# A change to a kernel

A Trainium2 kernel in raw Bass. Each change is traced through the code before it is run; then its result is given, and at the end why.

## The inputs

From the reference program:

~~~python
kernel_name = 'mk_seq_preln_d1_jaxref_r4_07a966'
~~~

The reference program's inputs, by name, type and shape:

~~~text
L0_attn_x: float32 [4, 512, 512]
L0_attn_Wq: float32 [512, 512]
L0_attn_bq: float32 [512]
L0_attn_Bq: float32 [16, 512]
L0_attn_Aq: float32 [512, 16]
L0_attn_Wk: float32 [512, 512]
L0_attn_bk: float32 [512]
L0_attn_Bk: float32 [16, 512]
L0_attn_Ak: float32 [512, 16]
L0_attn_Wv: float32 [512, 512]
L0_attn_bv: float32 [512]
L0_attn_Bv: float32 [16, 512]
L0_attn_Av: float32 [512, 16]
L0_attn_Wo: float32 [512, 512]
L0_attn_bo: float32 [512]
L0_attn_Bo: float32 [16, 512]
L0_attn_Ao: float32 [512, 16]
L0_ffn_w_gate: float32 [512, 2048]
L0_ffn_w_up: float32 [512, 2048]
L0_ffn_w_down: float32 [2048, 512]
~~~

## The kernel

This version passes the check below. Parts that the changes do not touch are left out, as marked.

~~~python
from contextlib import ExitStack
import concourse.bass as bass
import concourse.mybir as mybir
P = 128
F32 = mybir.dt.float32
F32R = mybir.dt.float32r
BF16 = mybir.dt.bfloat16
ALU = mybir.AluOpType
ACT = mybir.ActivationFunctionType
AX = mybir.AxisListType
BATCHES, L, D = 4, 512, 512
HEADS, HD, RANK = 16, 32, 16
FF = 2048
KT = D // P
TT = L // P
KK = L // P
GH = P // HD
GROUPS = HEADS // GH
NT = BATCHES * TT
J = 4
SB = FF // (J * P)
LORA = 8.0 / RANK
SCALE = HD ** -0.5
EPS = 1e-5
STACK = 3 * HD
UNITS = KK * GH
LAST = BATCHES - 1
PJ_LN, PJ_V, PJ_O = TT, TT, TT
AT_LN = 0
AT_Q0 = AT_LN + PJ_LN
AT_V = AT_Q0 + 2
AT_Q1 = AT_V + PJ_V
AT_Q = (AT_Q0, AT_Q1, AT_Q1 + 2)
PJ_START = AT_Q1 + 4
PJ_BODY = 2 * GROUPS + PJ_LN + PJ_V + PJ_O
STACK_DMAS = 16 * 3 * GH
M_AFTER = [0, 0] + [1] * 12 + [2, 2]
LN_AFTER = {1: 1, 8: 2, 10: 3}
def pj_use(what, slot=0):
    if what in ("q", "k"):
        return (0, 6, 8, 10)[slot] + (what == "k")
    return {"ln": 2, "v": 12, "o": 16}[what]
def block_kernel(nc, x, wqkvo, lora_b, lora_a, bias_cols, bo_rows, w_gu, w_down, out):
    x2_dram = nc.dram_tensor("x2_dram", [NT, P, D], F32, kind="Internal").ap()
# ... lines 45 to 49 left out
    with ExitStack() as ctx:
        def sb(name, at_kb, shape, dt=F32):
            return nc.alloc_sbuf_tensor_at(name, [P] + shape, dt, offset=start + int(at_kb * 1024))
        def sem(name):
            return ctx.enter_context(nc.semaphore(name))
        w_hi = [sb(f"w_hi_{n}", 16 * i, [KT, D], F32R) for i, n in enumerate("qkvo")]
        w_lo = [sb(f"w_lo_{n}", 16 * i + 8, [KT, D], F32R) for i, n in enumerate("qkvo")]
        w_raw = [sb(f"w_raw_{n}", 16 * i + 8, [KT, D]) for i, n in enumerate("qkvo")]
# ... lines 58 to 60 left out
        Q_HI, Q_LO, K_LO, K_HI = range(4)
        qk_parts1 = sb("qk_parts1", 128, [4, L], F32R)
        x_in = sb("x_in", 88, [2, D])
        x_res = sb("x_res", 92, [2, D])
        probs = sb("probs", 96, [2, GH, L])
        oT_hi = sb("oT_hi", 96, [GROUPS, L], F32R)
        oT_lo = sb("oT_lo", 104, [GROUPS, L], F32R)
        x_all = sb("x_all", 96, [3 * TT, D])
        p_sum = sb("p_sum", 112, [GH, L])
        v_sb = sb("v_sb", 120, [KK, D])
        o_raw = sb("o_raw", 128, [GROUPS, L])
        recip = sb("recip", 136, [L])
        bo_sb = sb("bo_sb", 138, [D])
        stacks = [sb(f"stack{g}", 140 + 16 * g, [2, GH, L], F32R) for g in range(GROUPS)]
        lora_stack = sb("lora_stack", 172, [2, 4, D], F32R)
        lora_raw = sb("lora_raw", 188, [2, 4, D])
        ident = sb("ident", 204, [P])
        row_max = sb("row_max", 204.5, [P], F32R)
        stats = sb("stats", 205, [4, 6])
        mv = sb("mv", 205.25, [NT, 2])
        rstd = sb("rstd", 205.5, [NT])
        neg_half = sb("neg_half", 205.75, [NT])
        var_eps = sb("var_eps", 206, [NT])
        neg_max = sb("neg_max", 206.25, [2, UNITS])
        bias = sb("bias", 206.5, [3, KT])
        ones = sb("ones", 206.75, [HD])
        gu_hi = sb("gu_hi", 0, [J, 2, KT * P], F32R)
        gu_lo = sb("gu_lo", 16, [J, 2, KT * P], F32R)
        gu_raw = sb("gu_raw", 16, [J, 2, KT * P])
# ... lines 90 to 108 left out
        xn2T_lo = sb("xn2T_lo", 172, [KT, NT * P], F32R)
        banks = [ctx.enter_context(nc.psum_tensor(f"bank{i}", [P, 512], F32)) for i in range(8)]
        ps_s, ps_m, ps_pj, ps_o, ps_sum = banks[0:2], banks[2:4], banks[4:6], banks[6], banks[7]
        ps_lora = [banks[i] for i in (0, 1, 6, 7, 2, 3)]
        ps_gate, ps_up, ps_y = banks[0:2], banks[2:4], banks[4:8]
        w_loaded = [sem(f"w_loaded_{n}") for n in "qkvo"]
        x_loaded = [sem(f"x_loaded{b}") for b in range(BATCHES)]
        lora_loaded, bias_loaded, bo_loaded = sem("lora_loaded"), sem("bias_loaded"), sem("bo_loaded")
        consts_ready, ident_zeroed = sem("consts_ready"), sem("ident_zeroed")
        lora_ready, lora_done = sem("lora_ready"), sem("lora_done")
        lora_zeroed, lora_hi, lora_lo = sem("lora_zeroed"), sem("lora_hi"), sem("lora_lo")
        stats_step, var_ready, rstd_ready = sem("stats_step"), sem("var_ready"), sem("rstd_ready")
        w_hi_done, w_lo_done = [[sem(f"w_{part}_done_{n}") for n in "qkvo"] for part in ("hi", "lo")]
        x_in_loaded = [sem(f"x_in_loaded{i}") for i in range(2)]
        xn_ready = sem("xn_ready")
        pj_ready, pj_done = sem("pj_ready"), sem("pj_done")
        xnT_hi_done, qk_hi_done = sem("xnT_hi_done"), sem("qk_hi_done")
# ... lines 126 to 139 left out
        x2_back = [sem(f"x2_back{c}") for c in range(BATCHES)]
        stats2_step, var2_ready, rstd2_ready = sem("stats2_step"), sem("var2_ready"), sem("rstd2_ready")
# ... lines 142 to 148 left out
        out_stored = sem("out_stored")
        def per_batch(body, eng, loop):
            body(0, True, False)
            with loop(1, LAST) as b:
                body(b, False, False)
            body(LAST, False, True)
        def per_block(step, loop):
            step(0, True, False)
            with loop(1, SB - 1) as s:
                step(s, False, False)
            step(SB - 1, False, True)
        def split_lora_lo(eng, ops, half):
            for side, copy in enumerate((2, 1)):
                eng.wait_ge(lora_hi, 2 * half + side + 1)
                if half and side:
                    eng.wait_ge(lora_lo, 3)
                rows, ms = slice(copy * HD, (copy + 1) * HD), slice(2 * half, 2 * half + 2)
                ops.tensor_tensor(lora_stack[rows, side, ms], lora_raw[rows, side, ms],
                                  lora_stack[rows, side, ms].bitcast(F32), ALU.subtract).then_inc(lora_lo, 1)
        def next_group(slot, b):
            return (slot + 1, b) if slot < GROUPS - 1 else (0, b + 1)
        def pj(b, what, slot=0, t=0):
            n = pj_use(what, slot)
            if isinstance(b, int) and b == LAST and what == "o":
                n = 2
            return PJ_START + PJ_BODY * b + n + t, (n + t) % 2
        block = ctx.enter_context(nc.Block())
        @block.sync
        def _(sp):
            sp.dma_start(x_all[:, 0:TT, :], x[:, 0:TT, :]).then_inc(x_loaded[0], 16)
            sp.wait_ge(lora_zeroed, 1)
            for copy in range(3):
                for side, factor in enumerate((lora_b, lora_a)):
                    sp.dma_start(lora_raw[copy * HD:copy * HD + RANK, side], factor).then_inc(lora_loaded, 16)
            for m in range(3):
                sp.dma_start(w_raw[m][:], wqkvo[m]).then_inc(w_loaded[m], 16)
                if m == 0:
                    sp.dma_start(bias[:], bias_cols).then_inc(bias_loaded, 16)
            for b in range(1, BATCHES - 1):
                sp.dma_start(x_all[:, b * TT:(b + 1) * TT, :], x[:, b * TT:(b + 1) * TT, :]).then_inc(x_loaded[b], 16)
            sp.dma_start(w_raw[3][:], wqkvo[3]).then_inc(w_loaded[3], 16)
            sp.wait_ge(xn_ready, TT)
            sp.dma_start(x_all[:, 0:TT, :], x[:, LAST * TT:, :]).then_inc(x_loaded[LAST], 16)
            sp.dma_start(bo_sb[:], bo_rows).then_inc(bo_loaded, 16)
            def held(value):
                return value if isinstance(value, int) else sp.snap(value)
            def stack(g, split, parts=qk_parts):
                sp.wait_ge(pj_done, split)
                for j in range(GH):
                    for row, (of_q, of_k) in enumerate(((Q_HI, K_HI), (Q_HI, K_LO), (Q_LO, K_HI))):
                        sp.dma_start(stacks[g][row * HD:(row + 1) * HD, :, j, :].bitcast(F32),
                                     parts[j * HD:(j + 1) * HD, of_q:of_k + 1:of_k - of_q, :].bitcast(F32))\
                          .then_inc(stack_loaded[g], 16)
            def load_x_in(b, t, transposed):
                at = held(((b + 1) * TT + t) * D)
                sp.wait_ge(pj_ready, transposed)
                sp.dma_start(x_in[:, t % 2, :], x_rows[:, bass.ds(at, D)]).then_inc(x_in_loaded[t % 2], 16)
            for g in range(3):
                if g == 2:
# ... lines 208 to 210 left out
            def body(b, first, last):
                for slot in range(GROUPS):
                    if not last and slot == 0:
                        for t in range(2 if first else 0, TT):
                            load_x_in(b, t, held(pj(b, "ln", 0, t - 2)[0] + 1) if t >= 2 else
                                      held(pj(b - 1, "ln", 0, t + 2)[0] + 1))
                    if slot == 0 or not last:
                        stack((slot + 3) % GROUPS, held(pj(b, "k", slot)[0] + 1))
                    if last and slot == 1:
                        sp.wait_ge(pj_ready, pj(b, "k", 0)[0] + 1)
                        for j in range(J):
                            sp.dma_start(gu_raw[:, j], w_gu[:, 0, j]).then_inc(gu_loaded[j], 16)
                        sp.dma_start(dn_raw[:], w_down[:, 0]).then_inc(dn_loaded, 16)
                        sp.wait_ge(stack_loaded[3], STACK_DMAS * BATCHES)
                        for c in range(BATCHES - 1):
                            if c == BATCHES - 2:
                                for i in range(2):
                                    sp.wait_ge(x2_stored[i], 16 * 2 * (BATCHES - 1))
                            sp.dma_start(y[:, c * TT:(c + 1) * TT, :],
                                         x2_dram[c * TT:(c + 1) * TT].rearrange("t p d -> p t d")).then_inc(x2_back[c], 16)
                for t in range(TT):
                    if t < 2:
                        at, stored = held((b * TT + t) * D), held(32 * b)
                        if not first:
                            sp.wait_ge(x2_stored[t], stored)
                        sp.dma_start(x_res[:, t, :], x_rows[:, bass.ds(at, D)]).then_inc(x_res_loaded[t], 16)
                for t in range(TT):
                    computed, at = held(pj(b, "o", 0, t)[0] + 1), held((b * TT + t) * P * D)
                    sp.wait_ge(pj_done, computed)
                    sp.dma_start(x2_flat[bass.ds(at, P * D)].rearrange("(p d) -> p d", p=P),
                                 x_res[:, t % 2, :]).then_inc(x2_stored[t % 2], 16)
                    if t < 2:
                        at, stored = held((b * TT + t + 2) * D), held(32 * b + 16)
                        sp.wait_ge(x2_stored[t], stored)
                        sp.dma_start(x_res[:, t, :], x_rows[:, bass.ds(at, D)]).then_inc(x_res_loaded[t], 16)
# ... lines 246 to 249 left out
            def block_step(s, first, last):
                if not first:
                    done, at = held(16 * s), held(s * J * D)
                    sp.wait_ge(down_ready, done)
                    sp.dma_start(dn_raw[:].rearrange("p j d -> p (j d)"), w_down_rows[:, bass.ds(at, J * D)]).then_inc(dn_loaded, 16)
                if not last:
                    for j in range(J):
                        done, at = held(16 * s + 12 + j + 1), held(((s + 1) * J + j) * 2 * KT * P)
                        sp.wait_ge(up_ready, done)
                        sp.dma_start(gu_raw[:, j].rearrange("p a n -> p (a n)"), w_gu_rows[:, bass.ds(at, 2 * KT * P)]).then_inc(gu_loaded[j], 16)
# ... lines 260 to 265 left out
        def _(pe):
            def three(dst, a_hi, a_lo, b_hi, b_lo, first, last):
                nc.tensor.matmul(dst, a_hi, b_hi, start=first, stop=False)
                nc.tensor.matmul(dst, a_hi, b_lo, start=False, stop=False)
                return nc.tensor.matmul(dst, a_lo, b_hi, start=False, stop=last)
            def pj_free(use):
                if not isinstance(use, int) or use >= 2:
                    pe.wait_ge(pj_done, use - 1)
            def project_q(m, g, use, bank, tiles=range(KT)):
                if 0 in tiles:
                    pj_free(use)
                for c in tiles:
                    last = three(ps_pj[bank][:], w_hi[m][:, c, g * P:(g + 1) * P], w_lo[m][:, c, g * P:(g + 1) * P],
                                 xnT_hi[:, c, :], xnT_lo[:, c, :], c == 0, c == KT - 1)
                if KT - 1 in tiles:
                    last.then_inc(pj_ready, 1)
            def project_v(t, use, bank):
                pj_free(use)
                for c in range(KT):
                    last = three(ps_pj[bank][:], xnT_hi[:, c, t * P:(t + 1) * P], xnT_lo[:, c, t * P:(t + 1) * P],
                                 w_hi[2][:, c, :], w_lo[2][:, c, :], c == 0, c == KT - 1)
                last.then_inc(pj_ready, 1)
            def transpose_x(t, use, bank):
                pj_free(use)
                for c in range(KT):
                    last = nc.tensor.transpose(ps_pj[bank][:, c * P:(c + 1) * P], x_in[:, t % 2, c * P:(c + 1) * P], ident[:])
                last.then_inc(pj_ready, 1)
            def maxima_tile(g, u, n):
                j, t = u // TT, u % TT
                if not isinstance(n, int) or n >= 2:
                    pe.wait_ge(m_done, n - 1)
                nc.tensor.matmul(ps_m[u % 2][:], stacks[g][0:STACK, 0, j, t * P:(t + 1) * P], stacks[g][0:STACK, 1, j, :],
                                 start=True, stop=True).then_inc(m_ready, 1)
            def transpose_max(group):
                pe.wait_ge(m_done, UNITS * (group + 1))
                if not isinstance(group, int) or group >= 2:
                    pe.wait_ge(recip_done, group - 1)
                nc.tensor.transpose(ps_sum[0:UNITS, 0:P], neg_max_of(group), ident[:]).then_inc(maxT_ready, 1)
            def neg_max_of(group):
                return neg_max[:, GPAR[0], :]
            GPAR = [0]
            def lora(uses):
                for n in uses:
                    m, c = n // KT, n % KT
                    if n >= len(ps_lora):
                        pe.wait_ge(lora_done, n - len(ps_lora) + 1)
                    pe.wait_ge(lora_lo, 2 * (m // 2 + 1))
                    nc.tensor.matmul(ps_lora[n % len(ps_lora)][:], lora_stack[0:STACK, 0, m, c * P:(c + 1) * P],
                                     lora_stack[0:STACK, 1, m, :],
                                     start=True, stop=True).then_inc(lora_ready, 1)
            lora(range(0, 6))
            pe.wait_ge(consts_ready, 3)
            for t in range(TT):
                pe.wait_ge(xn_ready, t + 1)
                transpose_x(t, AT_LN + t, (AT_LN + t) % 2)
            lora(range(6, 10))
# ... lines 322 to 421 left out
            def transpose_xn2(c):
                for t in range(TT):
                    if c == 0 and t == 0:
                        pe.wait_ge(pj_done, pj(LAST, "o", 0, TT - 1)[0] + 1)
                    if c >= 3:
                        pe.wait_ge(y_done, TT * (c - 3) + t + 1)
                    pe.wait_ge(xn2_ready, TT * c + t + 1)
                    for k in range(KT):
                        mm = nc.tensor.transpose(ps_y[t][:, k * P:(k + 1) * P], xn2[:, t, k * P:(k + 1) * P], ident[:])
                    mm.then_inc(xn2T_ready, 1)
            def down(q, s, c):
                if c == 0:
                    pe.wait_ge(ffw_lo, 5 * s + 5)
                pe.wait_ge(hT_lo_done, q + 1)
                pe.wait_ge(hT_hi_done, q + 1)
                for t in range(TT):
                    if not isinstance(q, int) or q >= 1:
                        pe.wait_ge(y_done, TT * (q - 1) + t + 1)
                    for j in range(J):
                        mm = three(ps_y[t][:], hT_hi[:, j, t * P:(t + 1) * P], hT_lo[:, j, t * P:(t + 1) * P],
                                   dn_hi[:, j, :], dn_lo[:, j, :], j == 0, j == J - 1)
                    mm.then_inc(down_ready, 1)
            transpose_xn2(0)
            def block_step(s, first, last):
                for c in range(BATCHES):
# ... lines 447 to 463 left out
                    if first and c >= 1:
                        pe.wait_ge(xn2T_done, min(TT * (c + 2), NT))
                    if c:
                        down(q - 1, s, c - 1)
                    elif not first:
                        down(q - 1, s - 1, BATCHES - 1)
            per_block(block_step, pe.Fori)
            down(NT - 1, SB - 1, BATCHES - 1)
        @block.gpsimd
        def _(pool):
            nc.gpsimd.memset(ident[:], 0.0).then_inc(ident_zeroed, 1)
            nc.gpsimd.memset(neg_half[:], -0.5).then_inc(consts_ready, 1)
            nc.gpsimd.memset(ones[:], 1.0).then_inc(consts_ready, 1)
            pool.wait_ge(ident_zeroed, 1)
            nc.gpsimd.affine_select(out=ident[:], in_=ident[:], compare_op=ALU.not_equal, fill=1.0, base=0,
                                    pattern=[[-1, P]], channel_multiplier=1).then_inc(consts_ready, 1)
            def inverse_deviation(b):
                pool.wait_ge(var_ready, b + 1)
                at = slice(b * TT, (b + 1) * TT)
                nc.gpsimd.tensor_tensor(rstd[:, at], var_eps[:, at], neg_half[:, at], ALU.pow).then_inc(rstd_ready, 1)
            def weight_lo(m):
                for c in range(KT):
                    pool.wait_ge(w_hi_done[m], c + 1)
                    nc.gpsimd.tensor_tensor(w_lo[m][:, c], w_raw[m][:, c], w_hi[m][:, c].bitcast(F32), ALU.subtract)\
                      .then_inc(w_lo_done[m], 1)
            for g in range(GROUPS):
                pool.wait_ge(consts_ready, 3 + g)
                nc.gpsimd.memset(stacks[g][STACK:STACK + 1, 1, :, :].bitcast(F32), 1.0).then_inc(consts_ready, 1)
            pool.wait_ge(consts_ready, 3 + GROUPS)
            inverse_deviation(0)
            pool.wait_ge(rstd_ready, 1)
            split_lora_lo(pool, nc.gpsimd, 1)
            pool.wait_ge(lora_lo, 4)
            weight_lo(0)
            weight_lo(2)
            inverse_deviation(1)
            inverse_deviation(2)
            weight_lo(3)
            inverse_deviation(3)
            def body(b, first, last):
                for slot in range(GROUPS):
                    group = GROUPS * b + slot
                    for kt in range(1, KK - 1):
                        for j in range(GH):
                            pool.wait_ge(exp_done, UNITS * group + GH * kt + j + 1)
                            if kt == 1:
                                if not isinstance(group, int) or group >= 1:
                                    pool.wait_ge(sum_ready, group)
                                a = probs[:, 0, j, :]
                            else:
                                pool.wait_ge(psum_added, 2 * GH * group + GH * (kt - 2) + j + 1)
                                a = p_sum[:, j, :]
                            nc.gpsimd.tensor_tensor(p_sum[:, j, :], a, probs[:, kt % 2, j, :], ALU.add).then_inc(psum_added, 1)
                if first:
                    pool.wait_ge(bo_loaded, 16)
                for t in range(TT):
                    pool.wait_ge(x_res_loaded[t % 2], 32 * b + 16 * (t // 2 + 1))
                    nc.gpsimd.tensor_tensor(x_res[:, t % 2, :], x_res[:, t % 2, :], bo_sb[:], ALU.add).then_inc(x_res_ready, 1)
            per_batch(body, pool, pool.Fori)
            def split_gu(s, j):
                pool.wait_ge(ffw_hi, 5 * s + j + 1)
                nc.gpsimd.tensor_tensor(gu_lo[:, j], gu_raw[:, j], gu_hi[:, j].bitcast(F32), ALU.subtract).then_inc(ffw_lo, 1)
            def split_dn(s):
                pool.wait_ge(ffw_hi, 5 * s + 5)
                nc.gpsimd.tensor_tensor(dn_lo[:], dn_raw[:], dn_hi[:].bitcast(F32), ALU.subtract).then_inc(ffw_lo, 1)
            def pow2(c):
                pool.wait_ge(var2_ready, c + 1)
                nc.gpsimd.tensor_tensor(rstd[:, 0:TT], var_eps[:, 0:TT], neg_half[:, 0:TT], ALU.pow).then_inc(rstd2_ready, 1)
            for j in range(J):
                split_gu(0, j)
# ... lines 534 to 537 left out
            def block_step(s, first, last):
                if not first:
                    split_dn(s)
                if not last:
                    for j in range(J):
                        split_gu(s + 1, j)
            per_block(block_step, pool.Fori)
        @block.scalar
        def _(act):
            def hi_of(dst, src, bias_col=None):
                if bias_col is None:
                    return nc.scalar.activation(dst, src, ACT.Copy)
                return nc.scalar.activation(dst, src, ACT.Identity, bias=bias_col)
            def xnT_part(t, use, bank):
                act.wait_ge(pj_ready, use + 1)
                hi_of(xnT_hi[:, :, t * P:(t + 1) * P],
                      ps_pj[bank][:].rearrange("p (c n) -> p c n", c=KT)).then_inc(xnT_hi_done, 1)
            def qk_part(m, g, use, bank, parts=qk_parts):
                act.wait_ge(pj_ready, use + 1)
                hi_of(parts[:, (Q_HI, K_HI)[m], :], ps_pj[bank][:], bias[:, m, g:g + 1]).then_inc(qk_hi_done, 1)
            def max_row(slot, group):
                act.wait_ge(maxT_ready, group + 1)
                if not isinstance(group, int) or group >= 1:
                    act.wait_ge(row_loaded, 16 * group)
                hi_of(row_max[0:UNITS, :], ps_sum[0:UNITS, 0:P]).then_inc(maxT_done, 1)
                act.wait_ge(maxT_done, group + 1)
                act.dma_start(stacks[slot][STACK:STACK + 1, 0, :, :].bitcast(F32), row_max[0:UNITS, :].bitcast(F32))\
                   .then_inc(row_loaded, 16)
            def weight_hi(m):
                for c in range(KT):
                    act.wait_ge(lora_done, KT * m + c + 1)
                    hi_of(w_hi[m][:, c], w_raw[m][:, c]).then_inc(w_hi_done[m], 1)
            act.wait_ge(lora_loaded, 16 * 6)
            for half in range(2):
                for side in range(2):
                    hi_of(lora_stack[0:STACK, side, 2 * half:2 * half + 2], lora_raw[0:STACK, side, 2 * half:2 * half + 2]).then_inc(lora_hi, 1)
            weight_hi(0)
            for t in range(TT):
                xnT_part(t, AT_LN + t, (AT_LN + t) % 2)
            weight_hi(1)
            act.wait_ge(bias_loaded, 16)
            weight_hi(2)
            qk_part(0, 0, AT_Q[0], AT_Q[0] % 2)
            qk_part(1, 0, AT_Q[0] + 1, (AT_Q[0] + 1) % 2)
            qk_part(0, 1, AT_Q[1], AT_Q[1] % 2, qk_parts1)
            qk_part(1, 1, AT_Q[1] + 1, (AT_Q[1] + 1) % 2, qk_parts1)
            max_row(0, 0)
            weight_hi(3)
            act.wait_ge(stack_loaded[0], STACK_DMAS)
            qk_part(0, 2, AT_Q[2], AT_Q[2] % 2)
            qk_part(1, 2, AT_Q[2] + 1, (AT_Q[2] + 1) % 2)
            act.wait_ge(var_ready, BATCHES)
            def body(b, first, last):
                for slot in range(GROUPS):
                    group = GROUPS * b + slot
                    nslot, nb = next_group(slot, b)
                    maxima = not (last and slot == GROUPS - 1)
                    for u in range(UNITS):
                        kt, j = u // GH, u % GH
                        n = UNITS * group + u
                        act.wait_ge(s_ready, n + 1)
                        if not (first and slot == 0 and kt < 2):
                            if j == 0:
                                act.wait_ge(pv_done, KK * group + kt - 1)
                            if kt == 1:
                                if j == 0:
                                    act.wait_ge(sum_ready, group)
                            else:
                                act.wait_ge(psum_added, 2 * GH * group + (j + 1 if kt else j + 1 - GH))
                        nc.scalar.activation(probs[:, kt % 2, j, :], ps_s[u % 2][:], ACT.Exp, scale=SCALE).then_inc(exp_done, 1)
                        if slot == 1 and not last and u in LN_AFTER:
                            xnT_part(LN_AFTER[u], *pj(b, "ln", 0, LN_AFTER[u]))
                    if maxima:
                        max_row(nslot, group + 1)
                    if slot == 0 or not last:
                        prev = (slot + 2) % GROUPS
                        act.wait_ge(stack_loaded[prev], STACK_DMAS * (b + (1 if slot < 2 else 2)))
                        qk_part(0, (slot + 3) % GROUPS, *pj(b, "q", slot))
                        qk_part(1, (slot + 3) % GROUPS, *pj(b, "k", slot))
                    if slot == 0 and not last:
                        xnT_part(0, *pj(b, "ln", 0, 0))
                    if last and slot == 2:
                        ffn_weights(0)
                act.wait_ge(o_raw_done, GROUPS * (b + 1))
                for g in range(GROUPS):
                    hi_of(oT_hi[:, g, :], o_raw[:, g, :], bias[:, 2, g:g + 1]).then_inc(oT_hi_done, 1)
            def gu_hi_part(s, j):
                act.wait_ge(gu_loaded[j], 16 * (s + 1))
                hi_of(gu_hi[:, j], gu_raw[:, j]).then_inc(ffw_hi, 1)
            def dn_hi_part(s):
                act.wait_ge(dn_loaded, 16 * (s + 1))
                hi_of(dn_hi[:], dn_raw[:]).then_inc(ffw_hi, 1)
            def ffn_weights(s):
                for j in range(J):
                    gu_hi_part(s, j)
                dn_hi_part(s)
            per_batch(body, act, act.Fori)
            def xn2T_part(c):
                for t in range(TT):
                    act.wait_ge(xn2T_ready, TT * c + t + 1)
                    hi_of(xn2T_hi[:, :, c * L + t * P:c * L + (t + 1) * P],
                          ps_y[t][:].rearrange("p (c n) -> p c n", c=KT)).then_inc(xn2T_hi_done, 1)
            xn2T_part(0)
            def block_step(s, first, last):
                for c in range(BATCHES):
                    q = BATCHES * s + c
                    def gate(j):
                        n = J * q + j
                        act.wait_ge(gate_ready, n + 1)
                        if not first or n >= 2:
                            act.wait_ge(h_ready, n - 1)
                        nc.scalar.activation(silu[:, j % 2, :], ps_gate[j % 2][:], ACT.Silu).then_inc(silu_done, 1)
                    def size(j):
                        act.wait_ge(h_ready, J * q + j + 1)
                        if not first or c >= 1:
                            act.wait_ge(mask_step, 10 * (q - 1) + 3)
                        nc.scalar.activation(h_abs[:, j, :], h[:, j, :], ACT.Abs).then_inc(abs_done, 1)
                    gate(0)
# ... lines 656 to 672 left out
                    if not first or c >= 1:
                        act.wait_ge(down_ready, TT * q)
                    act.wait_ge(h_kept, J * (q + 1))
                    hi_of(hT_hi[:], h[:]).then_inc(hT_hi_done, 1)
            per_block(block_step, act.Fori)
        @block.vector
        def _(dve):
            def statistics(src, step, var_sem, mean_at, loaded, count):
                dve.wait_ge(loaded, 16)
                for t in range(TT):
                    nc.vector.bn_stats(stats[:, t, :], src(t)).then_inc(step, 1)
                for t in range(TT):
                    dve.wait_ge(step, (2 * TT) * count + t + 1)
                    nc.vector.bn_aggr(mv[:, mean_at + t, :], stats[:, t, :]).then_inc(step, 1)
                dve.wait_ge(step, (2 * TT) * (count + 1))
                nc.vector.tensor_scalar(var_eps[:, mean_at:mean_at + TT], mv[:, mean_at:mean_at + TT, 1], EPS, None,
                                        ALU.add).then_inc(var_sem, 1)
            def normalise(dst, src, mean, r):
                return nc.vector.tensor_scalar(dst, src, mean, r, ALU.subtract, ALU.mult)
            def xnT_part(t, use, bank, n):
                dve.wait_ge(xnT_hi_done, n + 1)
                nc.vector.tensor_tensor(xnT_lo[:, :, t * P:(t + 1) * P],
                                        ps_pj[bank][:].rearrange("p (c n) -> p c n", c=KT),
                                        xnT_hi[:, :, t * P:(t + 1) * P].bitcast(F32), ALU.subtract).then_inc(pj_done, 1)
            def qk_part(m, g, bank, n, parts=qk_parts):
                dve.wait_ge(qk_hi_done, n + 1)
                nc.vector.scalar_tensor_tensor(parts[:, (Q_LO, K_LO)[m], :], ps_pj[bank][:], bias[:, m, g:g + 1],
                                               parts[:, (Q_HI, K_HI)[m], :].bitcast(F32), ALU.add, ALU.subtract).then_inc(pj_done, 1)
            def v_part(t, use, bank):
                dve.wait_ge(pj_ready, use + 1)
                nc.vector.tensor_copy(v_sb[:, t, :], ps_pj[bank][:]).then_inc(pj_done, 1)
            def reduce(u, n, par):
                dve.wait_ge(m_ready, n + 1)
                nc.vector.tensor_reduce(neg_max[:, par, u:u + 1], ps_m[u % 2][:], AX.X, ALU.max, negate=True).then_inc(m_done, 1)
            def lora_part(m):
                dve.wait_ge(w_loaded[m], 16)
                for c in range(KT):
                    n = KT * m + c
                    dve.wait_ge(lora_ready, n + 1)
                    nc.vector.scalar_tensor_tensor(w_raw[m][:, c, :], ps_lora[n % len(ps_lora)][:], LORA, w_raw[m][:, c, :],
                                                   ALU.mult, ALU.add).then_inc(lora_done, 1)
            def batch_statistics(b):
                statistics(lambda t: x_all[:, b % 3 * TT + t, :], stats_step, var_ready, b * TT, x_loaded[b], b)
            nc.vector.memset(lora_raw[0:STACK], 0.0).then_inc(lora_zeroed, 1)
            split_lora_lo(dve, nc.vector, 0)
            batch_statistics(0)
            lora_part(0)
            dve.wait_ge(rstd_ready, 1)
            for t in range(2):
                normalise(x_in[:, t, :], x_all[:, t, :], mv[:, t, 0:1], rstd[:, t:t + 1]).then_inc(xn_ready, 1)
            for t in range(TT):
                xnT_part(t, AT_LN + t, (AT_LN + t) % 2, t)
                if t < 2:
                    normalise(x_in[:, t, :], x_all[:, t + 2, :], mv[:, t + 2, 0:1], rstd[:, t + 2:t + 3]).then_inc(xn_ready, 1)
            lora_part(1)
            for c in range(KT):
                dve.wait_ge(w_hi_done[1], c + 1)
                nc.vector.tensor_tensor(w_lo[1][:, c], w_raw[1][:, c], w_hi[1][:, c].bitcast(F32), ALU.subtract)\
                  .then_inc(w_lo_done[1], 1)
            dve.wait_ge(bias_loaded, 16)
            lora_part(2)
            qk_part(0, 0, AT_Q[0] % 2, 0)
            qk_part(1, 0, (AT_Q[0] + 1) % 2, 1)
            batch_statistics(1)
            for t in range(TT):
                v_part(t, AT_V + t, (AT_V + t) % 2)
            batch_statistics(2)
            lora_part(3)
            for u in range(UNITS):
                reduce(u, u, 0)
                if u == 9:
                    qk_part(0, 1, AT_Q[1] % 2, 2, qk_parts1)
            qk_part(1, 1, (AT_Q[1] + 1) % 2, 3, qk_parts1)
            batch_statistics(3)
            qk_part(0, 2, AT_Q[2] % 2, 4)
            qk_part(1, 2, (AT_Q[2] + 1) % 2, 5)
            def body(b, first, last):
                for slot in range(GROUPS):
                    group = GROUPS * b + slot
                    maxima = not (last and slot == GROUPS - 1)
                    m_next = 0
                    if slot == 0 and first:
                        dve.wait_ge(rstd_ready, BATCHES)
                    for u in range(UNITS):
                        if slot == 1 and not last and u in LN_AFTER:
                            t = LN_AFTER[u]
                            ln_use, bank = pj(b, "ln", 0, t)
                            xnT_part(t, ln_use, bank, TT * (b + 1) + t)
                        if slot < 2 and not last and u in (6, 7):
                            next_tile(b, 2 * slot + u - 6)
                        if maxima:
                            for _ in range(M_AFTER[u]):
                                reduce(m_next, UNITS * (group + 1) + m_next, (slot + 1) % 2)
                                m_next += 1
                    dve.wait_ge(sum_ready, group + 1)
                    nc.vector.reciprocal(recip[:], ps_sum[:]).then_inc(recip_done, 1)
                    dve.wait_ge(recip_done, group + 1)
                    if slot == 0 and not first:
                        dve.wait_ge(oT_hi_done, GROUPS * b)
                    nc.vector.tensor_tensor(o_raw[:, slot, :], ps_o[:], recip[:], ALU.mult).then_inc(o_raw_done, 1)
                    if slot == 0 or not last:
                        for m, what in enumerate("qk"):
                            qk_part(m, (slot + 3) % GROUPS, pj(b, what, slot)[1], 6 + 8 * b + 2 * slot + m)
                    if slot == 0 and not last:
                        xnT_part(0, *pj(b, "ln", 0, 0), TT * (b + 1))
                for g in range(GROUPS):
                    if not last and g < 3:
                        v_part(g, *pj(b, "v", 0, g))
                    dve.wait_ge(oT_hi_done, GROUPS * b + g + 1)
                    nc.vector.scalar_tensor_tensor(oT_lo[:, g, :], o_raw[:, g, :], bias[:, 2, g:g + 1],
                                                   oT_hi[:, g, :].bitcast(F32), ALU.add, ALU.subtract).then_inc(oT_lo_done, 1)
                if not last:
                    v_part(3, *pj(b, "v", 0, 3))
                for t in range(TT):
                    o_use, bank = pj(b, "o", 0, t)
                    dve.wait_ge(pj_ready, o_use + 1)
                    dve.wait_ge(x_res_ready, TT * b + t + 1)
                    nc.vector.tensor_tensor(x_res[:, t % 2, :], ps_pj[bank][:], x_res[:, t % 2, :], ALU.add).then_inc(pj_done, 1)
            def next_tile(b, t):
                at = (b + 1) * TT + t
                dve.wait_ge(x_in_loaded[t % 2], 32 * b + 16 * (t // 2 + 1))
                normalise(x_in[:, t % 2, :], x_in[:, t % 2, :], mv[:, bass.ds(at, 1), 0], rstd[:, bass.ds(at, 1)]).then_inc(xn_ready, 1)
            per_batch(body, dve, dve.Fori)
            def norm2(c):
                statistics(lambda t: y[:, c * TT + t, :], stats2_step, var2_ready, 0, x2_back[c], c)
                dve.wait_ge(rstd2_ready, c + 1)
                for t in range(TT):
                    if c:
                        dve.wait_ge(xn2T_ready, TT * (c - 1) + t + 1)
                    normalise(xn2[:, t, :], y[:, c * TT + t, :], mv[:, t, 0:1], rstd[:, t:t + 1]).then_inc(xn2_ready, 1)
            def xn2T_part(c):
                for t in range(TT):
                    dve.wait_ge(xn2T_hi_done, TT * c + t + 1)
                    at = slice(c * L + t * P, c * L + (t + 1) * P)
                    nc.vector.tensor_tensor(xn2T_lo[:, :, at], ps_y[t][:].rearrange("p (c n) -> p c n", c=KT),
                                            xn2T_hi[:, :, at].bitcast(F32), ALU.subtract).then_inc(xn2T_done, 1)
            norm2(0)
            xn2T_part(0)
            def add_down(q, c):
                for t in range(TT):
                    dve.wait_ge(down_ready, TT * q + t + 1)
                    nc.vector.tensor_tensor(y[:, c * TT + t, :], ps_y[t][:], y[:, c * TT + t, :], ALU.add).then_inc(y_done, 1)
            def block_step(s, first, last):
                for c in range(BATCHES):
# ... lines 817 to 819 left out
                    for j in range(J):
# ... lines 821 to 823 left out
                        if j == 0 and not (first and c == 0):
                            dve.wait_ge(hT_hi_done, q)
                            dve.wait_ge(hT_lo_done, q)
                        nc.vector.tensor_tensor(h[:, j, :], ps_up[j % 2][:], silu[:, j % 2, :], ALU.mult).then_inc(h_ready, 1)
                        if first and j == 1 and c < BATCHES - 1:
                            xn2T_part(c + 1)
                    step = 10 * q
                    dve.wait_ge(abs_done, J * (q + 1))
                    nc.vector.tensor_tensor(pair_max[:], h_abs[:, 0:J:2, :], h_abs[:, 1:J:2, :], ALU.max).then_inc(mask_step, 1)
                    nc.vector.tensor_tensor(pair_min[:], h_abs[:, 0:J:2, :], h_abs[:, 1:J:2, :], ALU.min).then_inc(mask_step, 1)
                    nc.vector.tensor_tensor(first_wins[:], h_abs[:, 0:J:2, :], h_abs[:, 1:J:2, :], ALU.is_ge).then_inc(mask_step, 1)
                    dve.wait_ge(mask_step, step + 2)
                    nc.vector.tensor_tensor(both_01[:], pair_min[:, 0, :], pair_max[:, 1, :], ALU.is_ge).then_inc(mask_step, 1)
                    nc.vector.tensor_tensor(both_23[:], pair_min[:, 1, :], pair_max[:, 0, :], ALU.is_gt).then_inc(mask_step, 1)
                    dve.wait_ge(mask_step, step + 5)
                    nc.vector.tensor_tensor(tilt[:], both_01[:], both_23[:], ALU.subtract).then_inc(mask_step, 1)
                    dve.wait_ge(mask_step, step + 6)
                    for i in range(2):
# ... lines 842 to 856 left out
def kernel(**inputs):
# ... lines 858 to 875 left out
    args = [nc.dram_tensor(k, v.shape, mybir.dt.from_np(v.dtype), kind="ExternalInput").ap() for k, v in arrays.items()]
    out = nc.dram_tensor("x_out", (P, NT, D), F32, kind="ExternalOutput").ap()
# ... lines 878 to 882 left out
~~~

## The check

Each version is built for the chip and then run in the instruction-level simulator with its race detector on. The run must end, and the outputs must be finite and agree with the reference within bounds. A version can fail by a data race, a semaphore race, a deadlock, NaN or inf, wrong values, a read of memory that it has not written, or a refusal by the build. The simulator fills memory that was never written with NaN and refuses most reads of bytes that still belong to an earlier tile.

## Change 1, to the kernel above

~~~diff
--- before.py
+++ after.py
@@ -35,7 +35,8 @@
 PJ_BODY = 2 * GROUPS + PJ_LN + PJ_V + PJ_O
 STACK_DMAS = 16 * 3 * GH
 M_AFTER = [0, 0] + [1] * 12 + [2, 2]
-LN_AFTER = {1: 1, 8: 2, 10: 3}
+LN_AFTER = {1: 1, 11: 2, 13: 3}
+STATS_AFTER, NORMALISE_AFTER = (3, 6), (9, 9)
 def pj_use(what, slot=0):
     if what in ("q", "k"):
         return (0, 6, 8, 10)[slot] + (what == "k")
@@ -65,7 +66,7 @@
         probs = sb("probs", 96, [2, GH, L])
         oT_hi = sb("oT_hi", 96, [GROUPS, L], F32R)
         oT_lo = sb("oT_lo", 104, [GROUPS, L], F32R)
-        x_all = sb("x_all", 96, [3 * TT, D])
+        x_first = sb("x_first", 96, [TT, D])
         p_sum = sb("p_sum", 112, [GH, L])
         v_sb = sb("v_sb", 120, [KK, D])
         o_raw = sb("o_raw", 128, [GROUPS, L])
@@ -77,10 +78,10 @@
         ident = sb("ident", 204, [P])
         row_max = sb("row_max", 204.5, [P], F32R)
         stats = sb("stats", 205, [4, 6])
-        mv = sb("mv", 205.25, [NT, 2])
-        rstd = sb("rstd", 205.5, [NT])
-        neg_half = sb("neg_half", 205.75, [NT])
-        var_eps = sb("var_eps", 206, [NT])
+        mv = sb("mv", 205.25, [TT, 2])
+        rstd = sb("rstd", 205.5, [TT])
+        neg_half = sb("neg_half", 205.75, [TT])
+        var_eps = sb("var_eps", 206, [TT])
         neg_max = sb("neg_max", 206.25, [2, UNITS])
         bias = sb("bias", 206.5, [3, KT])
         ones = sb("ones", 206.75, [HD])
@@ -112,7 +113,7 @@
         ps_lora = [banks[i] for i in (0, 1, 6, 7, 2, 3)]
         ps_gate, ps_up, ps_y = banks[0:2], banks[2:4], banks[4:8]
         w_loaded = [sem(f"w_loaded_{n}") for n in "qkvo"]
-        x_loaded = [sem(f"x_loaded{b}") for b in range(BATCHES)]
+        x_first_loaded = sem("x_first_loaded")
         lora_loaded, bias_loaded, bo_loaded = sem("lora_loaded"), sem("bias_loaded"), sem("bo_loaded")
         consts_ready, ident_zeroed = sem("consts_ready"), sem("ident_zeroed")
         lora_ready, lora_done = sem("lora_ready"), sem("lora_done")
@@ -175,20 +176,15 @@
         block = ctx.enter_context(nc.Block())
         @block.sync
         def _(sp):
-            sp.dma_start(x_all[:, 0:TT, :], x[:, 0:TT, :]).then_inc(x_loaded[0], 16)
-            sp.wait_ge(lora_zeroed, 1)
+            sp.dma_start(x_first[:], x[:, 0:TT, :]).then_inc(x_first_loaded, 16)
+            sp.wait_ge(lora_zeroed, 2)
             for copy in range(3):
                 for side, factor in enumerate((lora_b, lora_a)):
                     sp.dma_start(lora_raw[copy * HD:copy * HD + RANK, side], factor).then_inc(lora_loaded, 16)
-            for m in range(3):
+            for m in range(4):
                 sp.dma_start(w_raw[m][:], wqkvo[m]).then_inc(w_loaded[m], 16)
                 if m == 0:
                     sp.dma_start(bias[:], bias_cols).then_inc(bias_loaded, 16)
-            for b in range(1, BATCHES - 1):
-                sp.dma_start(x_all[:, b * TT:(b + 1) * TT, :], x[:, b * TT:(b + 1) * TT, :]).then_inc(x_loaded[b], 16)
-            sp.dma_start(w_raw[3][:], wqkvo[3]).then_inc(w_loaded[3], 16)
-            sp.wait_ge(xn_ready, TT)
-            sp.dma_start(x_all[:, 0:TT, :], x[:, LAST * TT:, :]).then_inc(x_loaded[LAST], 16)
             sp.dma_start(bo_sb[:], bo_rows).then_inc(bo_loaded, 16)
             def held(value):
                 return value if isinstance(value, int) else sp.snap(value)
@@ -472,14 +468,15 @@
         @block.gpsimd
         def _(pool):
             nc.gpsimd.memset(ident[:], 0.0).then_inc(ident_zeroed, 1)
+            nc.gpsimd.memset(lora_raw[0:STACK, 1], 0.0).then_inc(lora_zeroed, 1)
+            pool.wait_ge(lora_zeroed, 1)
             nc.gpsimd.memset(neg_half[:], -0.5).then_inc(consts_ready, 1)
             nc.gpsimd.memset(ones[:], 1.0).then_inc(consts_ready, 1)
             pool.wait_ge(ident_zeroed, 1)
             nc.gpsimd.affine_select(out=ident[:], in_=ident[:], compare_op=ALU.not_equal, fill=1.0, base=0,
                                     pattern=[[-1, P]], channel_multiplier=1).then_inc(consts_ready, 1)
-            def inverse_deviation(b):
-                pool.wait_ge(var_ready, b + 1)
-                at = slice(b * TT, (b + 1) * TT)
+            def inverse_deviation(n, at):
+                pool.wait_ge(var_ready, n + 1)
                 nc.gpsimd.tensor_tensor(rstd[:, at], var_eps[:, at], neg_half[:, at], ALU.pow).then_inc(rstd_ready, 1)
             def weight_lo(m):
                 for c in range(KT):
@@ -490,19 +487,18 @@
                 pool.wait_ge(consts_ready, 3 + g)
                 nc.gpsimd.memset(stacks[g][STACK:STACK + 1, 1, :, :].bitcast(F32), 1.0).then_inc(consts_ready, 1)
             pool.wait_ge(consts_ready, 3 + GROUPS)
-            inverse_deviation(0)
+            inverse_deviation(0, slice(0, TT))
             pool.wait_ge(rstd_ready, 1)
             split_lora_lo(pool, nc.gpsimd, 1)
             pool.wait_ge(lora_lo, 4)
             weight_lo(0)
             weight_lo(2)
-            inverse_deviation(1)
-            inverse_deviation(2)
             weight_lo(3)
-            inverse_deviation(3)
             def body(b, first, last):
                 for slot in range(GROUPS):
                     group = GROUPS * b + slot
+                    if slot < 2 and not last:
+                        inverse_deviation(2 * b + slot + 1, slice(2 * slot, 2 * slot + 2))
                     for kt in range(1, KK - 1):
                         for j in range(GH):
                             pool.wait_ge(exp_done, UNITS * group + GH * kt + j + 1)
@@ -586,7 +582,6 @@
             act.wait_ge(stack_loaded[0], STACK_DMAS)
             qk_part(0, 2, AT_Q[2], AT_Q[2] % 2)
             qk_part(1, 2, AT_Q[2] + 1, (AT_Q[2] + 1) % 2)
-            act.wait_ge(var_ready, BATCHES)
             def body(b, first, last):
                 for slot in range(GROUPS):
                     group = GROUPS * b + slot
@@ -677,16 +672,17 @@
             per_block(block_step, act.Fori)
         @block.vector
         def _(dve):
-            def statistics(src, step, var_sem, mean_at, loaded, count):
-                dve.wait_ge(loaded, 16)
-                for t in range(TT):
+            def statistics(src, step, var_sem, loaded, count, tiles=range(TT), arrived=16):
+                n = len(tiles)
+                dve.wait_ge(loaded, arrived)
+                for t in tiles:
                     nc.vector.bn_stats(stats[:, t, :], src(t)).then_inc(step, 1)
-                for t in range(TT):
-                    dve.wait_ge(step, (2 * TT) * count + t + 1)
-                    nc.vector.bn_aggr(mv[:, mean_at + t, :], stats[:, t, :]).then_inc(step, 1)
-                dve.wait_ge(step, (2 * TT) * (count + 1))
-                nc.vector.tensor_scalar(var_eps[:, mean_at:mean_at + TT], mv[:, mean_at:mean_at + TT, 1], EPS, None,
-                                        ALU.add).then_inc(var_sem, 1)
+                for i, t in enumerate(tiles):
+                    dve.wait_ge(step, count + i + 1)
+                    nc.vector.bn_aggr(mv[:, t, :], stats[:, t, :]).then_inc(step, 1)
+                dve.wait_ge(step, count + 2 * n)
+                at = slice(tiles[0], tiles[0] + n)
+                nc.vector.tensor_scalar(var_eps[:, at], mv[:, at, 1], EPS, None, ALU.add).then_inc(var_sem, 1)
             def normalise(dst, src, mean, r):
                 return nc.vector.tensor_scalar(dst, src, mean, r, ALU.subtract, ALU.mult)
             def xnT_part(t, use, bank, n):
@@ -711,19 +707,17 @@
                     dve.wait_ge(lora_ready, n + 1)
                     nc.vector.scalar_tensor_tensor(w_raw[m][:, c, :], ps_lora[n % len(ps_lora)][:], LORA, w_raw[m][:, c, :],
                                                    ALU.mult, ALU.add).then_inc(lora_done, 1)
-            def batch_statistics(b):
-                statistics(lambda t: x_all[:, b % 3 * TT + t, :], stats_step, var_ready, b * TT, x_loaded[b], b)
-            nc.vector.memset(lora_raw[0:STACK], 0.0).then_inc(lora_zeroed, 1)
+            nc.vector.memset(lora_raw[0:STACK, 0], 0.0).then_inc(lora_zeroed, 1)
+            statistics(lambda t: x_first[:, t, :], stats_step, var_ready, x_first_loaded, 0)
             split_lora_lo(dve, nc.vector, 0)
-            batch_statistics(0)
             lora_part(0)
             dve.wait_ge(rstd_ready, 1)
             for t in range(2):
-                normalise(x_in[:, t, :], x_all[:, t, :], mv[:, t, 0:1], rstd[:, t:t + 1]).then_inc(xn_ready, 1)
+                normalise(x_in[:, t, :], x_first[:, t, :], mv[:, t, 0:1], rstd[:, t:t + 1]).then_inc(xn_ready, 1)
             for t in range(TT):
                 xnT_part(t, AT_LN + t, (AT_LN + t) % 2, t)
                 if t < 2:
-                    normalise(x_in[:, t, :], x_all[:, t + 2, :], mv[:, t + 2, 0:1], rstd[:, t + 2:t + 3]).then_inc(xn_ready, 1)
+                    normalise(x_in[:, t, :], x_first[:, t + 2, :], mv[:, t + 2, 0:1], rstd[:, t + 2:t + 3]).then_inc(xn_ready, 1)
             lora_part(1)
             for c in range(KT):
                 dve.wait_ge(w_hi_done[1], c + 1)
@@ -733,17 +727,14 @@
             lora_part(2)
             qk_part(0, 0, AT_Q[0] % 2, 0)
             qk_part(1, 0, (AT_Q[0] + 1) % 2, 1)
-            batch_statistics(1)
             for t in range(TT):
                 v_part(t, AT_V + t, (AT_V + t) % 2)
-            batch_statistics(2)
             lora_part(3)
             for u in range(UNITS):
                 reduce(u, u, 0)
                 if u == 9:
                     qk_part(0, 1, AT_Q[1] % 2, 2, qk_parts1)
             qk_part(1, 1, (AT_Q[1] + 1) % 2, 3, qk_parts1)
-            batch_statistics(3)
             qk_part(0, 2, AT_Q[2] % 2, 4)
             qk_part(1, 2, (AT_Q[2] + 1) % 2, 5)
             def body(b, first, last):
@@ -751,15 +742,15 @@
                     group = GROUPS * b + slot
                     maxima = not (last and slot == GROUPS - 1)
                     m_next = 0
-                    if slot == 0 and first:
-                        dve.wait_ge(rstd_ready, BATCHES)
                     for u in range(UNITS):
                         if slot == 1 and not last and u in LN_AFTER:
                             t = LN_AFTER[u]
                             ln_use, bank = pj(b, "ln", 0, t)
                             xnT_part(t, ln_use, bank, TT * (b + 1) + t)
-                        if slot < 2 and not last and u in (6, 7):
-                            next_tile(b, 2 * slot + u - 6)
+                        if slot < 2 and not last and u == STATS_AFTER[slot]:
+                            next_statistics(b, slot)
+                        if slot < 2 and not last and u == NORMALISE_AFTER[slot]:
+                            next_normalise(b, slot)
                         if maxima:
                             for _ in range(M_AFTER[u]):
                                 reduce(m_next, UNITS * (group + 1) + m_next, (slot + 1) % 2)
@@ -788,13 +779,17 @@
                     dve.wait_ge(pj_ready, o_use + 1)
                     dve.wait_ge(x_res_ready, TT * b + t + 1)
                     nc.vector.tensor_tensor(x_res[:, t % 2, :], ps_pj[bank][:], x_res[:, t % 2, :], ALU.add).then_inc(pj_done, 1)
-            def next_tile(b, t):
-                at = (b + 1) * TT + t
-                dve.wait_ge(x_in_loaded[t % 2], 32 * b + 16 * (t // 2 + 1))
-                normalise(x_in[:, t % 2, :], x_in[:, t % 2, :], mv[:, bass.ds(at, 1), 0], rstd[:, bass.ds(at, 1)]).then_inc(xn_ready, 1)
+            def next_statistics(b, pair):
+                dve.wait_ge(x_in_loaded[1], 32 * b + 16 * (pair + 1))
+                statistics(lambda t: x_in[:, t % 2, :], stats_step, var_ready, x_in_loaded[0], 2 * TT * (b + 1) + TT * pair,
+                           range(2 * pair, 2 * pair + 2), 32 * b + 16 * (pair + 1))
+            def next_normalise(b, pair):
+                dve.wait_ge(rstd_ready, 2 * b + pair + 2)
+                for t in range(2 * pair, 2 * pair + 2):
+                    normalise(x_in[:, t % 2, :], x_in[:, t % 2, :], mv[:, t, 0:1], rstd[:, t:t + 1]).then_inc(xn_ready, 1)
             per_batch(body, dve, dve.Fori)
             def norm2(c):
-                statistics(lambda t: y[:, c * TT + t, :], stats2_step, var2_ready, 0, x2_back[c], c)
+                statistics(lambda t: y[:, c * TT + t, :], stats2_step, var2_ready, x2_back[c], 2 * TT * c)
                 dve.wait_ge(rstd2_ready, c + 1)
                 for t in range(TT):
                     if c:
~~~

### Trace

1. Hunks, in order.
- Constants: `LN_AFTER` moves t=2,3 to u=11,13. `STATS_AFTER` and `NORMALISE_AFTER` are new.
- SBUF: `x_all` (24 KiB at 96) becomes `x_first` (8 KiB at 96). `mv`, `rstd`, `neg_half`, `var_eps` shrink to TT entries.
- Semaphores: `x_loaded[b]` becomes `x_first_loaded`.
- SP: `lora_zeroed` wait goes 1→2, weight loads run for m=0..3, batch loads and `wait_ge(xn_ready, TT)` go.
- Pool: new memset of `lora_raw[0:STACK, 1]` with `lora_zeroed` inc and wait 1. `inverse_deviation(n, at)` moves partly into the body.
- ACT: `wait_ge(var_ready, BATCHES)` goes.
- DVE: `statistics` takes tiles. The memset covers side 0 only. The first statistics move ahead of `split_lora_lo(dve, ..., 0)`. `next_tile` becomes `next_statistics` and `next_normalise`.

2. Space and aliasing. `x_first` is 4·512·4 = 8 KiB, 96..104, under `probs` (96..112). Does removing ACT's `var_ready` wait let an Exp overwrite `x_first` too early? The last reads are the normalises of tiles 2 and 3, each incrementing `xn_ready`. PE waits `xn_ready, t + 1` before `transpose_x(t)`, whose `pj_ready` gates ACT's `xnT_part`, which ACT issues before any Exp. That chain orders the reuse.

3. Removed SP wait on `xn_ready`. It guarded reloading `x_all[:, 0:TT]`, and that load is gone. `bo_sb` occupies 138..140, between `recip` (136..138) and `stack0` (140). No fault appears in the printed lines.

4. `stats_step`. The first call makes 4+4 = 8. Body b=0 pair 0 has count = 8·1+0 = 8: two bn_stats give 10, two bn_aggr give 12 = count+2n. Pair 1 starts at 12 and ends at 16. b=1 pair 0 starts at 16. b=2 pair 1 starts at 28 and ends at 32. `norm2` passes `2 * TT * c`, matching 8 per chunk.

5. `var_ready` and `rstd_ready`. One increment comes from the prologue. Pool n=2b+slot+1 waits 2b+slot+2: 2, 3 for b=0; 4, 5 for b=1; 6, 7 for b=2. DVE's `next_normalise` waits `2 * b + pair + 2`, the same numbers. Each write of `var_eps` for a pair follows the previous batch's `rstd_ready` wait, so Pool has finished reading it.

6. `x_in`. `next_statistics` waits both semaphores at 32b+16(pair+1): 16 and 32 for b=0, 48 and 64 for b=1. SP issues two loads per parity per batch, so these are the correct counts, provided the left-out lines 208 to 210 issue tiles 0 and 1 of b=0. The second pair's load waits for the transpose of t-2, hence follows the in-place normalise. Reading for statistics and then overwriting in place is closed by the `rstd_ready` wait, which follows the statistics.

7. Body progress. Pool blocks at slot start on `var_ready`, while ACT from u=8 needs `psum_added`. DVE reaches statistics at u=3 after two reduces, ahead of Pool's need. In slot 1 normalise is at u=9 and xnT at 11 and 13. PE's placement of the transposes lies in lines 322 to 421, left out, so whether they wait in a compatible place cannot be settled.

8. `lora_zeroed`. Two engines now increment it: `nc.gpsimd.memset(lora_raw[0:STACK, 1], 0.0).then_inc(lora_zeroed, 1)` and `nc.vector.memset(lora_raw[0:STACK, 0], 0.0).then_inc(lora_zeroed, 1)`. SP waits for 2, the total, so both halves are zeroed before the LoRA DMAs. Pool, however, executes `pool.wait_ge(lora_zeroed, 1)` right after its own memset. Which increment meets it? DVE's memset is its first instruction and waits for nothing, and Pool's waits for nothing. The Trainium skill says the engines run in parallel and synchronise only through semaphores. Either increment can bring the value to 1, so the wait does not identify its producer. The memory behind it is harmless, since Pool's next memset touches `neg_half`; but the wait itself is ambiguous.

9. `lora_lo`, because of the moved statistics. DVE gives two increments in half 0, and Pool two in half 1. PE waits `2 * (m // 2 + 1)` = 2 before m=0,1 matmuls. Can a Pool increment count toward that 2?
- Before the change, Pool passed `inverse_deviation(0)` and `rstd_ready, 1` first. That needs `var_ready` 1, incremented by DVE after `split_lora_lo(dve, nc.vector, 0)` in program order. So Pool's increments came third and fourth.
- After it, DVE's statistics precede the split. `var_ready` 1 says nothing about DVE's two `lora_lo` increments.
- Pool's half 1 side 0 then needs only `lora_hi` 3, and `wait_ge(lora_lo, 3)` applies only to side 1. DVE's half 0 waits `lora_hi` 1 and 2. ACT issues all four `lora_hi` without waiting on `lora_lo`.

10. Consequence of step 9. With Pool's side 0 done and one DVE increment, `lora_lo` = 2, and PE's wait passes although half 0's second subtract may be unfinished. PE would read `lora_stack[..., 1, 0:2]` rows that DVE is still to write. Could another wait of PE close this? `lora(range(0, 6))` is PE's first printed call and waits only `lora_lo` for n<6. Nothing printed closes it. Pool's wait for 3 at side 1 can likewise be met only after both DVE increments plus Pool's own, or after all earlier ones, so it is unambiguous at that point.

11. Operand legality. Pool's memset is SBUF only, partitions 0..95, fp32. `mv[:, at, 1]`, a two-tile slice with a fixed column, keeps the form of the old four-tile operand. `rstd[:, t:t + 1]` is a [P,1] scalar. Nothing new for the build to refuse.

12. Weighing. Counts, aliasing and operands hold in the printed lines. Two waits lost their unique producers: `lora_zeroed` ≥ 1 on Pool, met at the very start, and `lora_lo` ≥ 2 on PE, whose old ordering went through the statistics. Both are unordered on every schedule as a matter of happens-before, whatever timing results. The data race at `lora_stack` follows from the second and comes later. The forecast is a semaphore race, first on `lora_zeroed`, with `lora_lo` behind it.

Verdict before the run: it fails with a semaphore race (chance of passing: 9 in 100).

### Result

The version failed with a semaphore race.

~~~text
SemaphoreRace: Pool (I-4875) waits for semaphore $112 lora_zeroed >= 1, which can be met by Pool (I-4873) (incremented it to 1) and also by DVE (I-6980) (incremented it to 2): on hardware the wait may pass after either.
~~~

## Trying a fix

Step 8 found it: Pool I-4873 and DVE I-6980 both increment `lora_zeroed`, so Pool's wait I-4875 for 1 has two producers. It must count both. Step 9's `lora_lo` slip needs Pool's first half-1 subtract held until DVE's two increments.

~~~diff
--- before.py
+++ after.py
@@ -162,6 +162,6 @@
             for side, copy in enumerate((2, 1)):
                 eng.wait_ge(lora_hi, 2 * half + side + 1)
-                if half and side:
-                    eng.wait_ge(lora_lo, 3)
+                if half:
+                    eng.wait_ge(lora_lo, 2 + side)
                 rows, ms = slice(copy * HD, (copy + 1) * HD), slice(2 * half, 2 * half + 2)
                 ops.tensor_tensor(lora_stack[rows, side, ms], lora_raw[rows, side, ms],
@@ -470,5 +470,5 @@
             nc.gpsimd.memset(ident[:], 0.0).then_inc(ident_zeroed, 1)
             nc.gpsimd.memset(lora_raw[0:STACK, 1], 0.0).then_inc(lora_zeroed, 1)
-            pool.wait_ge(lora_zeroed, 1)
+            pool.wait_ge(lora_zeroed, 2)
             nc.gpsimd.memset(neg_half[:], -0.5).then_inc(consts_ready, 1)
             nc.gpsimd.memset(ones[:], 1.0).then_inc(consts_ready, 1)
~~~

Both `lora_zeroed` increments are now counted, and neither memset waits for anything. On `lora_lo`, DVE's increments are first and second, Pool's third and fourth, so PE's wait for 2 names DVE's work. DVE's split does not need Pool's split, so no cycle arises there. The main risk is a hidden deadlock: `NORMALISE_AFTER` delays `xn_ready`, while PE's transpose positions are in left-out lines. Chance of passing: 80 in 100.

The patched version passed the check.

The pass confirms the patched counts in the simulator; the version was not run on a chip. The second hunk adds more order than needed: Pool's wait for 2 now also holds it for DVE's memset, whose bytes Pool's next instructions do not touch. The try's "It must count both" is too strong: no printed line needs this wait of Pool's, so by the code leaving it out would also end the ambiguity (not run). In the first hunk, Pool's half-1 split waits for DVE's half-0 split. The two splits share no data, but with one `lora_lo` for both this order is what makes PE's wait for 2 name DVE's work, and it removes the early read the code shows; separate semaphores would be another way. Neither hunk was tested alone, so the `lora_lo` one is not proven by a run.

## Why change 1 failed

The deciding rule comes from the message: a wait that either of two unordered increments can meet is refused. Before the change DVE alone incremented `lora_zeroed`, and only SP waited, for 1. `lora_lo` was protected by Pool's wait for `rstd_ready`, which followed DVE's split through `var_ready`.

By the code, a chip would not be harmed by Pool's `lora_zeroed` wait: its next memset writes `neg_half`, and SP still needs both increments. PE's wait for 2 on `lora_lo` is another matter: it could let PE read `lora_stack` early (not run).

The trace in hindsight. Step 8 decided it. Step 7 is false in "after two reduces": `M_AFTER` gives 0, 0, 1 for u=0..2, and the statistics at u=3 come before that trip's reduce, so one reduce precedes them in slot 0. Step 12 is false in "lost their unique producers" for `lora_zeroed`: Pool's wait is new in this change; only the `lora_lo` wait lost an ordering. The second fault, steps 9 and 10, is sound by the code, but no run showed it. Steps 3, 6 and 7 rested partly on left-out lines; the pass settles those doubts for the checker only.

To carry over. When work on one semaphore is divided between two engines, or moved ahead of a wait chain, check, for every wait below the total count, that each increment it does not count is ordered after the wait or after the increments that it counts.
